# A change to a kernel

A Trainium2 kernel in Tile for eight cores. Each change is traced through the code before it is run; then its result is given, and at the end why.

## The inputs

From the reference program:

~~~python
kernel_name = 'mk_recurrent_d2_jaxref_r8_0ba7a1'
~~~

The reference program's inputs, by name, type and shape, before any split over the cores:

~~~text
L0_attn_x: bfloat16 [4, 256, 512]
L0_attn_wq: bfloat16 [512, 512]
L0_attn_wk: bfloat16 [512, 512]
L0_attn_wv: bfloat16 [512, 512]
L0_attn_wo: bfloat16 [512, 512]
L0_ffn_gate_w: bfloat16 [8, 512]
L0_ffn_gate_b: bfloat16 [8]
L0_ffn_expert_w: bfloat16 [8, 512, 512]
L0_ffn_expert_b: bfloat16 [8, 512]
L1_attn_w_qkv: bfloat16 [768, 512]
L1_attn_b_qkv: bfloat16 [768]
L1_attn_w_dense: bfloat16 [512, 512]
L1_attn_b_dense: bfloat16 [512]
L1_ffn_router_w: bfloat16 [4, 512]
L1_ffn_A: bfloat16 [4, 16, 512]
L1_ffn_B: bfloat16 [4, 512, 16]
~~~

## The kernel

This version passes the check below. Lines that stand in the diff are not repeated here, as marked.

~~~python
import numpy as np
import ml_dtypes
import concourse.bass as bass
from concourse import mybir
from concourse.libnrt import (
    PhysicalAddress,
    get_dma_mask_from_physical,
    logical_to_physical_core_id,
)
F32 = mybir.dt.float32
BF = mybir.dt.bfloat16
H = mybir.dt.float16
U32 = mybir.dt.uint32
ALU = mybir.AluOpType
ACTF = mybir.ActivationFunctionType
AX = mybir.AxisListType
# ... lines 17 to 55 stand in the diff
    me = arm.logical
    rank = me % 8
    dst = me - rank + (rank ^ 1)
    ps, pd = _phys(arm, me), _phys(arm, dst)
    return PhysicalAddress.from_phys(pd), get_dma_mask_from_physical(ps, pd)
def _phys(arm, logical):
    return logical_to_physical_core_id(logical, arm.node_id_4, trn_type="TRN2")
def kernel(tc, ins, outs):
    nc = tc.nc
    v, s, g, te, sy = nc.vector, nc.scalar, nc.gpsimd, nc.tensor, nc.sync
    tab_np, cst_np = _tables()
    tab_d = nc.inline_tensor(tab_np, name="tab_d")
    cst_d = nc.inline_tensor(cst_np, name="cst_d")
# ... lines 69 to 249 stand in the diff
            te.transpose(psg[:, c, :], gw[:, c * 128 : (c + 1) * 128], cst[0:12, 0:12])
        v.tensor_copy(gT[:], psg[:])
        psl = psB.tile([128, 2, 8], F32, name="psb")
        for c in range(4):
# ... lines 254 to 260 stand in the diff
        v.tensor_tensor(lg[:], psl[:, 0, :], t8[:], op=ALU.subtract)
        v.scalar_tensor_tensor(lg[:], lg[:], rs0[:], gb[:], op0=ALU.mult, op1=ALU.add)
        def top(lg):
            m8 = wk.tile([128, 8], F32, name="m8")
            i8 = wk.tile([128, 8], U32, name="i8")
            f8 = wk.tile([128, 8], F32, name="f8")
            v.max(m8[:], lg)
            v.max_index(i8[:], m8[:], lg)
            v.tensor_copy(f8[:], i8[:])
            return m8, f8
# ... lines 271 to 381 stand in the diff
        v.tensor_tensor(df[:, 0:1], m8[:, 1:2], m8[:, 0:1], op=ALU.subtract)
        s.activation(df[:, 1:2], df[:, 0:1], ACTF.Exp)
        v.tensor_scalar(df[:, 2:3], df[:, 1:2], 1.0, None, op0=ALU.add)
        v.reciprocal(df[:, 3:4], df[:, 2:3])
        g4 = wk.tile([128, 2, 4], F32, name="g4")
        v.tensor_scalar(df[:, 2:3], df[:, 3:4], 4.0, None, op0=ALU.mult)
        v.tensor_scalar(g4[:, 0, :], iota8[:, 0:4], f8[:, 1:2], df[:, 1:2], op0=ALU.is_equal, op1=ALU.mult)
        v.scalar_tensor_tensor(g4[:, 1, :], iota8[:, 0:4], f8[:, 0:1], g4[:, 0, :], op0=ALU.is_equal, op1=ALU.add)
# ... lines 390 to 408 stand in the diff
~~~

## The check

Each version is built for the chip and then run in the instruction-level simulator with its race detector on. The run must end, and the outputs must be finite and agree with the reference within bounds. A version can fail by a data race, a semaphore race, a deadlock, NaN or inf, wrong values, a read of memory that it has not written, or a refusal by the build. The simulator fills memory that was never written with NaN and refuses most reads of bytes that still belong to an earlier tile. Tile gives a tile its slot at its first write; tiles of one tag take their slots in the order in which the code first writes them, while other ready work may be reordered; a deadlock over slots is found when the kernel is built.

## Change 1, to the kernel above

~~~diff
--- before.py
+++ after.py
@@ -17,39 +17,38 @@
 NEG = -1.0e30
 EPS = 1e-5
 def input_shard_spec():
-    return {"L0_attn_x": (("core_a", "core_b"), None, None)}
+    return {
+        "L0_attn_x": (("core_a", "core_b"), None, None),
+        "L0_attn_wq": ("hbm", None),
+        "L0_attn_wk": ("hbm", None),
+        "L0_attn_wv": ("hbm", None),
+        "L1_attn_w_qkv": ("hbm", None),
+        "L1_attn_b_qkv": ("hbm",),
+    }
 def _tables():
-    pos = np.arange(256)
-    th = pos.astype(np.float32)
+    p = np.arange(128)
+    th = np.arange(256).astype(np.float32)
     inv = (1.0 / np.float32(1e6) ** (np.arange(0, 16, 2, dtype=np.float32) / np.float32(16))).astype(np.float32)
     fr = (th[:, None] * inv[None, :]).astype(np.float32)
     emb = np.concatenate([fr, fr], -1)
     c1, s1 = np.cos(emb), np.sin(emb)
     s1 = np.concatenate([-s1[:, :8], s1[:, 8:]], -1)
     c0, s0 = np.cos(th), np.sin(th)
-    tab = np.zeros((8, 128, 48), np.float32)
-    p = np.arange(128)
-    for pid in range(8):
-        h = pid & 1
-        own = np.arange(128) + 128 * h
-        oth = np.arange(128) + 128 * (1 - h)
-        t = tab[pid]
-        t[:, 0], t[:, 1], t[:, 2] = c0[own], s0[own], -s0[own]
-        t[:, 3], t[:, 4], t[:, 5] = c0[oth], s0[oth], -s0[oth]
-        t[:, 6] = NEG if h == 0 else 0.0
-        even = ((p % 32) < 16).astype(np.float32)
-        t[:, 7], t[:, 8] = 0.25 * even, 0.25 * (1 - even)
-        t[:, 9], t[:, 10] = even / 16, (1 - even) / 16
-        t[:, 11] = -0.5
-        t[:, 16:32] = c1[own]
-        t[:, 32:48] = s1[own]
-    tab = tab.reshape(8 * 128, 48)
+    tab = np.zeros((128, 80), np.float32)
+    even = ((p % 32) < 16).astype(np.float32)
+    for b in range(2):
+        r = p + 128 * b
+        tab[:, 3 * b], tab[:, 3 * b + 1], tab[:, 3 * b + 2] = c0[r], s0[r], -s0[r]
+        tab[:, 16 + 16 * b : 32 + 16 * b] = c1[r]
+        tab[:, 48 + 16 * b : 64 + 16 * b] = s1[r]
+    tab[:, 6], tab[:, 7] = 0.25 * even, 0.25 * (1 - even)
+    tab[:, 8], tab[:, 9] = even / 16, (1 - even) / 16
     cst = np.zeros((128, 648), np.float32)
     cst[:, 0:128] = np.eye(128)
     cst[:, 128:256] = np.where(p[None, :] > p[:, None], NEG, 0)
     cst[:, 256:384] = np.where(p[:, None] > p[None, :], NEG, 0)
-    cst[0::32, 384:640] = -1
-    cst[1::32, 512:640] = 1
+    cst[0::32, 384:512] = -1
+    cst[1::32, 512:640] = -1
     cst[:, 640:648] = np.arange(8)[None, :]
     return tab, cst.astype(ml_dtypes.bfloat16)
 def _pair_target(arm):
@@ -69,181 +68,252 @@
     x = ins["L0_attn_x"]
     out = outs[0]
     groups = [list(range(8))]
-    pid = sy.partition_id()
-    half = pid % 2
+    ENG = mybir.EngineType
     with (
         tc.sbuf_pool(name="one", bufs=1) as one,
         tc.sbuf_pool(name="wk", bufs=2) as wk,
-        tc.psum_pool(name="psA", bufs=2) as psA,
-        tc.psum_pool(name="psB", bufs=3) as psB,
+        tc.psum_pool(name="psA", bufs=5) as psA,
+        tc.psum_pool(name="psB", bufs=1) as psB,
+        tc.psum_pool(name="psO", bufs=1) as psO,
         tc.psum_pool(name="psY", bufs=1) as psY,
     ):
         xt = [one.tile([128, 512], BF, name=f"x{b}") for b in range(2)]
-        sy.dma_start(out=xt[0][:], in_=x[0, bass.ds(half * 128, 128), :])
-        sy.dma_start(out=xt[1][:], in_=x[0, bass.ds(128 - half * 128, 128), :])
-        tab = one.tile([128, 48], F32, name="tab")
-        sy.dma_start(out=tab[:], in_=tab_d[bass.ds(pid * 128, 128), :])
+        sy.dma_start(out=xt[0][:], in_=x[0, 0:128, :])
+        s.dma_start(out=xt[1][:], in_=x[0, 128:256, :])
         cst = one.tile([128, 648], BF, name="cst")
         s.dma_start(out=cst[:], in_=cst_d[:, :])
+        tab = one.tile([128, 80], F32, name="tab")
+        s.dma_start(out=tab[:], in_=tab_d[:, :])
         def wT(name, src, rows):
             t = one.tile([128, 4, rows], BF, name=name)
             sy.dma_start_transpose(out=t[:], in_=src)
             return t
-        wkT = wT("wkT", ins["L0_attn_wk"][:, :], 512)
-        wqT = wT("wqT", ins["L0_attn_wq"][:, :], 512)
-        wvT = wT("wvT", ins["L0_attn_wv"][:, :], 512)
-        xTo = wT("xTo", xt[0][:], 128)
+        wkT = wT("wkT", ins["L0_attn_wk"][:, :], 256)
+        wqT = wT("wqT", ins["L0_attn_wq"][:, :], 256)
+        wvT = wT("wvT", ins["L0_attn_wv"][:, :], 256)
+        half = sy.partition_id() % 2
+        xo_ = one.tile([128, 512], BF, name="xown")
+        sy.dma_start(out=xo_[:], in_=x[0, bass.ds(half * 128, 128), :])
+        xTo = wT("xTo", xo_[:], 128)
         ewT = [wT(f"ewT{e}", ins["L0_ffn_expert_w"][e, :, :], 512) for e in range(8)]
         woT = wT("woT", ins["L0_attn_wo"][:, :], 512)
-        wqkvT = wT("wqkvT", ins["L1_attn_w_qkv"][:, :], 768)
+        wqkvT = wT("wqkvT", ins["L1_attn_w_qkv"][:, :], 384)
         aT = wT("aT", ins["L1_ffn_A"][:, :, :].flatten_outer_dims(), 64)
+        wdT = wT("wdT", ins["L1_attn_w_dense"][:, :], 512)
         gw = one.tile([12, 512], BF, name="gw")
-        g.dma_start(out=gw[0:8, :], in_=ins["L0_ffn_gate_w"][:, :])
-        g.dma_start(out=gw[8:12, :], in_=ins["L1_ffn_router_w"][:, :])
         gb = one.tile([128, 8], BF, name="gb")
-        g.dma_start(out=gb[:], in_=ins["L0_ffn_gate_b"][:].unsqueeze(0).to_broadcast([128, 8]))
         eb = one.tile([8, 512], BF, name="eb")
-        g.dma_start(out=eb[:], in_=ins["L0_ffn_expert_b"][:, :])
-        bq = one.tile([1, 768], BF, name="bq")
-        g.dma_start(out=bq[:], in_=ins["L1_attn_b_qkv"][:].unsqueeze(0))
+        bq = one.tile([1, 384], BF, name="bq")
         bd = one.tile([1, 512], BF, name="bd")
-        g.dma_start(out=bd[:], in_=ins["L1_attn_b_dense"][:].unsqueeze(0))
         bn = one.tile([128, 4, 4, 16], BF, name="bn")
+        s.dma_start(out=gw[0:8, :], in_=ins["L0_ffn_gate_w"][:, :])
+        s.dma_start(out=gw[8:12, :], in_=ins["L1_ffn_router_w"][:, :])
+        s.dma_start(out=gb[:], in_=ins["L0_ffn_gate_b"][:].unsqueeze(0).to_broadcast([128, 8]))
+        s.dma_start(out=eb[:], in_=ins["L0_ffn_expert_b"][:, :])
+        sy.dma_start(out=bq[:], in_=ins["L1_attn_b_qkv"][:].unsqueeze(0))
+        sy.dma_start(out=bd[:], in_=ins["L1_attn_b_dense"][:].unsqueeze(0))
         for e in range(4):
-            g.dma_start(out=bn[:, :, e, :], in_=ins["L1_ffn_B"][e, :, :].rearrange("(o p) r -> p o r", p=128))
-        wdn = one.tile([128, 4, 512], BF, name="wdn")
-        s.dma_start(out=wdn[:], in_=ins["L1_attn_w_dense"][:, :].rearrange("(o p) c -> p o c", p=128))
+            sy.dma_start(out=bn[:, :, e, :], in_=ins["L1_ffn_B"][e, :, :].rearrange("(o p) r -> p o r", p=128))
         idb = cst[:, 0:128]
         triS, triT = cst[:, 128:256], cst[:, 256:384]
-        sel = cst[:, 384:640].rearrange("p (b k) -> p b k", b=2)
+        sel = cst[:, 384:640].rearrange("p (e k) -> p e k", e=2)
         idh = one.tile([128, 128], H, name="idh")
         v.tensor_copy(idh[:], idb)
-        iota8 = one.tile([128, 8], F32, name="iota8")
-        v.tensor_copy(iota8[:], cst[:, 640:648])
-        onesb = one.tile([128, 128], BF, name="onesb")
-        v.memset(onesb[:], 1.0)
-        onesz = one.tile([128, 2, 32], BF, name="onesz")
-        v.memset(onesz[:], 0.0)
-        v.memset(onesz[:, 0, 0:16], 1.0)
-        v.memset(onesz[:, 1, 16:32], 1.0)
-        om = tab[:, 6:7]
-        mpads = []
-        for i in range(2):
-            t = one.tile([128, 2, 4, 32], BF, name=f"mpad{i}")
-            g.memset(t[:], 0.0)
-            v.tensor_copy(t[:, :, :, 1], om.unsqueeze(2).to_broadcast([128, 2, 4]))
-            mpads.append(t)
+        mhalf = one.tile([128, 1], F32, name="mhalf")
+        v.memset(mhalf[:], -0.5)
         def layernorm(src, name):
             st = wk.tile([128, 6], F32, name="st")
             mv = one.tile([128, 2], F32, name="mv" + name)
             v.bn_stats(st[:], src)
             v.bn_aggr(mv[:], st[:])
+            rs = one.tile([128, 1], F32, name="rs" + name)
             ve = wk.tile([128, 1], F32, name="ve")
-            rs = one.tile([128, 1], F32, name="rs" + name)
             v.tensor_scalar(ve[:], mv[:, 1:2], EPS, None, op0=ALU.add)
-            g.tensor_tensor(rs[:], ve[:], tab[:, 11:12], op=ALU.pow)
+            g.tensor_tensor(rs[:], ve[:], mhalf[:], op=ALU.pow)
+            return mv, rs
+        def normed(src, mv, rs, name):
             xn = one.tile([128, 512], H, name="xn" + name)
             v.tensor_scalar(xn[:], src, mv[:, 0:1], rs[:], op0=ALU.subtract, op1=ALU.mult)
-            return xn, mv, rs
-        def transpose4(dst, src, ident, dt, copy):
-            ps = psB.tile([128, 4, 128], dt, name="psb")
+            return xn
+        def transpose4(dst, src, copy):
+            ps = psA.tile([128, 4, 128], H, name="psa")
             for c in range(4):
-                te.transpose(ps[:, c, :], src[:, c * 128 : (c + 1) * 128], ident)
+                te.transpose(ps[:, c, :], src[:, c * 128 : (c + 1) * 128], idh[:])
             copy(dst, ps[:])
         def vcopy(d, a):
             v.tensor_copy(d, a)
         def scopy(d, a):
             s.activation(d, a, ACTF.Copy)
+        ms = tc.manual_schedule(engines={ENG.PE})
+        ms.__enter__()
         xnT = one.tile([128, 4, 2, 128], H, name="xnT")
-        ln = []
+        stats = [layernorm(xt[b][:], f"0{b}") for b in range(2)]
         for b in range(2):
-            r = layernorm(xt[b][:], f"0{b}")
-            ln.append(r)
-            transpose4(xnT[:, :, b, :], r[0][:], idh[:], H, scopy)
-        def proj(w, b, cols=512):
-            ps = psB.tile([128, 512], F32, name="psb")
-            for c in range(4):
-                te.matmul(ps[:], lhsT=xnT[:, c, b, :], rhs=w[:, c, :], start=c == 0, stop=c == 3)
+            xn = normed(xt[b][:], *stats[b], f"0{b}")
+            transpose4(xnT[:, :, b, :], xn[:], scopy)
+        iota8 = one.tile([128, 8], F32, name="iota8")
+        g.tensor_copy(iota8[:], cst[:, 640:648])
+        onesb = one.tile([128, 128], BF, name="onesb")
+        g.memset(onesb[:], 1.0)
+        mpad = one.tile([128, 2, 2, 4, 32], BF, name="mpad")
+        g.memset(mpad[:], 0.0)
+        va0 = one.tile([128, 2, 16, 17], H, name="va0")
+        g.memset(va0[:, :, :, 16:17], 1.0)
+        va1 = one.tile([128, 2, 4, 17], H, name="va1")
+        g.memset(va1[:, :, :, 16:17], 1.0)
+        def proj(w):
+            ps = psA.tile([128, 2, 256], F32, name="psa")
+            for b in range(2):
+                for c in range(4):
+                    te.matmul(ps[:, b, :], lhsT=xnT[:, c, b, :], rhs=w[:, c, :], start=c == 0, stop=c == 3, skip_group_check=True)
             return ps
-        def rope0(ps, b):
-            a = wk.tile([128, 256, 2], F32, name="ra")
-            o = wk.tile([128, 256, 2], H, name="ro")
-            pv = ps[:].rearrange("p (n t) -> p n t", t=2)
-            s.activation(a[:], pv, ACTF.Copy, scale=tab[:, 3 * b : 3 * b + 1])
-            v.scalar_tensor_tensor(o[:, :, 0], pv[:, :, 1], tab[:, 3 * b + 2 : 3 * b + 3], a[:, :, 0], op0=ALU.mult, op1=ALU.add)
-            v.scalar_tensor_tensor(o[:, :, 1], pv[:, :, 0], tab[:, 3 * b + 1 : 3 * b + 2], a[:, :, 1], op0=ALU.mult, op1=ALU.add)
-            return o[:].rearrange("p n t -> p (n t)")
-        kT = one.tile([128, 4, 2, 128], H, name="kT0")
-        qz = one.tile([128, 4, 2, 128], H, name="qz0")
-        def make_qz(dst, src, mcol):
-            ps = psB.tile([128, 4, 128], H, name="psb")
-            for c in range(4):
-                te.transpose(ps[:, c, :], src[:, c * 128 : (c + 1) * 128], idh[:])
-            v.tensor_scalar(dst[:, :, 0, :], ps[:], tab[:, mcol : mcol + 1], None, op0=ALU.mult)
-            s.activation(dst[:, :, 1, :], ps[:], ACTF.Copy, scale=tab[:, mcol + 1 : mcol + 2])
-        for b in range(2):
-            kr = rope0(proj(wkT, b), b)
-            transpose4(kT[:, :, b, :], kr, idh[:], H, vcopy)
-        qr = rope0(proj(wqT, 0), 0)
-        make_qz(qz, qr, 7)
-        vz = []
-        for b in range(2):
-            t = one.tile([128, 16, 2, 32], H, name=f"vz0{b}")
-            g.memset(t[:], 0.0)
-            ps = proj(wvT, b)
-            pv = ps[:].rearrange("p (n e d) -> p n e d", e=2, d=16)
-            s.activation(t[:, :, 0, 0:16], pv[:, :, 0, :], ACTF.Copy)
-            v.tensor_copy(t[:, :, 1, 16:32], pv[:, :, 1, :])
-            vz.append(t)
-        def attention(name, qz, kt_of, vz_of):
-            ctxT = one.tile([128, 4, 128], H, name="ctxT" + name)
-            for j in range(4):
-                mp = mpads[j % 2]
-                for h in range(2):
-                    pS = psA.tile([128, 2, 2, 2, 128], F32, name="psa")
-                    for gi in range(2):
-                        gg = 2 * h + gi
-                        r = slice(32 * gg, 32 * gg + 32)
-                        te.matmul(pS[:, gi, :, 0, :], lhsT=idb, rhs=triS.unsqueeze(1).to_broadcast([128, 2, 128]), start=True, stop=False, skip_group_check=True)
-                        for e in range(2):
-                            te.matmul(pS[:, gi, e, :, :], lhsT=qz[r, j, e, :], rhs=kt_of(j)[r, :, :], start=False, stop=True, skip_group_check=True)
-                    mx = wk.tile([128, 2, 2, 2], F32, name="mx")
-                    v.tensor_reduce(mx[:], pS[:], axis=AX.X, op=ALU.max)
-                    v.scalar_tensor_tensor(
-                        mp[:, :, 2 * h : 2 * h + 2, 0].rearrange("p e g -> p g e"),
-                        mx[:, :, :, 1], om, mx[:, :, :, 0], op0=ALU.add, op1=ALU.max)
+        def rope0(ps, name):
+            o = one.tile([128, 2, 128, 2], H, name=name)
+            for b in range(2):
+                a = wk.tile([128, 128, 2], F32, name="ra")
+                pv = ps[:, b, :].rearrange("p (n t) -> p n t", t=2)
+                s.activation(a[:], pv, ACTF.Copy, scale=tab[:, 3 * b : 3 * b + 1])
+                v.scalar_tensor_tensor(o[:, b, :, 0], pv[:, :, 1], tab[:, 3 * b + 2 : 3 * b + 3], a[:, :, 0], op0=ALU.mult, op1=ALU.add)
+                v.scalar_tensor_tensor(o[:, b, :, 1], pv[:, :, 0], tab[:, 3 * b + 1 : 3 * b + 2], a[:, :, 1], op0=ALU.mult, op1=ALU.add)
+            return o[:].rearrange("p b n t -> p b (n t)")
+        def make_kT(src, name):
+            ps = psA.tile([128, 2, 2, 128], H, name="psa")
+            for b in range(2):
+                for j in range(2):
+                    te.transpose(ps[:, j, b, :], src[:, b, j * 128 : (j + 1) * 128], idh[:])
+            kT = one.tile([128, 2, 2, 128], H, name=name)
+            scopy(kT[:], ps[:])
+            return kT
+        def make_qz(src, mcol, name):
+            ps = psA.tile([128, 2, 2, 128], H, name="psa")
+            for b in range(2):
+                for j in range(2):
+                    te.transpose(ps[:, j, b, :], src[:, b, j * 128 : (j + 1) * 128], idh[:])
+            qz = one.tile([128, 2, 2, 2, 128], H, name=name)
+            v.tensor_scalar(qz[:, :, 0, :, :], ps[:], tab[:, mcol : mcol + 1], None, op0=ALU.mult)
+            s.activation(qz[:, :, 1, :, :], ps[:], ACTF.Copy, scale=tab[:, mcol + 1 : mcol + 2])
+            return qz
+        psk = proj(wkT)
+        psq = proj(wqT)
+        kr = rope0(psk, "kr0")
+        psv = proj(wvT)
+        qr = rope0(psq, "qr0")
+        kT0 = make_kT(kr, "kT0")
+        qz0 = make_qz(qr, 6, "qz0")
+        scopy(va0[:, :, :, 0:16], psv[:].rearrange("p b (h d) -> p b h d", d=16))
+        def attention(name, kT, qz, va_of, fill):
+            ctx = one.tile([128, 2, 256], H, name="ctx" + name)
+            ctxT = one.tile([128, 2, 2, 128], H, name="ctxT" + name)
+            mT = one.tile([128, 2, 2, 128], BF, name="mT" + name)
+            rows = [slice(32 * i, 32 * i + 32) for i in range(4)]
+            pts = {}
+            def bank():
+                return psA.tile([128, 2, 2, 128], F32, name="psa")
+            def s_b0(gp):
+                ps = [bank(), bank()]
+                for p in range(2):
+                    te.matmul(ps[p][:].rearrange("a b c k -> a (b c) k"), lhsT=idb, rhs=triS.unsqueeze(1).to_broadcast([128, 4, 128]), start=True, stop=False, skip_group_check=True)
+                for j in range(2):
+                    for e in range(2):
+                        for p in range(2):
+                            r = rows[2 * gp + p]
+                            te.matmul(ps[p][:, j, e, :], lhsT=qz[r, j, e, 0, :], rhs=kT[r, j, 0, :], start=False, stop=True, skip_group_check=True)
+                for p in range(2):
+                    v.tensor_reduce(mpad[:, :, 0, 2 * gp + p, 0:2], ps[p][:], axis=AX.X, op=ALU.max)
+            def s_b1(j, gp):
+                ps = [bank(), bank()]
+                for p in range(2):
+                    te.matmul(ps[p][:, :, 1, :], lhsT=idb, rhs=triS.unsqueeze(1).to_broadcast([128, 2, 128]), start=True, stop=False, skip_group_check=True)
+                for e in range(2):
+                    for p in range(2):
+                        r = rows[2 * gp + p]
+                        te.matmul(ps[p][:, e, 0, :], lhsT=qz[r, j, e, 1, :], rhs=kT[r, j, 0, :], start=True, stop=True, skip_group_check=True)
+                        te.matmul(ps[p][:, e, 1, :], lhsT=qz[r, j, e, 1, :], rhs=kT[r, j, 1, :], start=False, stop=True, skip_group_check=True)
+                for p in range(2):
+                    v.tensor_reduce(mpad[:, j, 1, 2 * gp + p, 0:2], ps[p][:].rearrange("a e b k -> a e (b k)"), axis=AX.X, op=ALU.max)
+            def m_t(j):
                 pm = psB.tile([128, 2, 128], BF, name="psb")
+                for b in range(2):
+                    te.transpose(pm[:, b, :], mpad[:, j, b, :, :].rearrange("p g r -> p (g r)"), idb)
+                scopy(mT[:, j, :, :], pm[:])
+            def t_k1(gp):
+                ps = [bank(), bank()]
+                for p in range(2):
+                    te.matmul(ps[p][:].rearrange("a b c k -> a (b c) k"), lhsT=idb, rhs=triT.unsqueeze(1).to_broadcast([128, 4, 128]), start=True, stop=False, skip_group_check=True)
+                for j in range(2):
+                    for p in range(2):
+                        r = rows[2 * gp + p]
+                        te.matmul(ps[p][:, j, :, :], lhsT=kT[r, j, 1, :], rhs=qz[r, j, :, 1, :], start=False, stop=False, skip_group_check=True)
                 for e in range(2):
-                    te.transpose(pm[:, e, :], mp[:, e, :, :].rearrange("p g r -> p (g r)"), idb)
-                mT = wk.tile([128, 2, 128], BF, name="mT")
-                v.tensor_copy(mT[:], pm[:])
-                pO = psB.tile([128, 2, 128], F32, name="psb")
-                pts = []
-                for h in range(2):
-                    pT = psA.tile([128, 2, 2, 2, 128], F32, name="psa")
-                    for gi in range(2):
-                        gg = 2 * h + gi
-                        r = slice(32 * gg, 32 * gg + 32)
-                        te.matmul(pT[:, gi, 0, :, :], lhsT=idb, rhs=triT.unsqueeze(1).to_broadcast([128, 2, 128]), start=True, stop=False, skip_group_check=True)
-                        for bk in range(2):
-                            te.matmul(pT[:, gi, bk, :, :], lhsT=kt_of(j)[r, bk, :], rhs=qz[r, j, :, :], start=False, stop=False, skip_group_check=True)
-                            te.matmul(pT[:, gi, bk, :, :], lhsT=sel[r, bk, :], rhs=mT[r, :, :], start=False, stop=True, skip_group_check=True)
-                    pt = wk.tile([128, 2, 2, 2, 128], BF, name=f"pt{h}")
-                    s.activation(pt[:], pT[:], ACTF.Exp)
-                    pts.append(pt)
-                for w in range(2):
-                    for h in range(2):
-                        for gi in range(2):
-                            gg = 2 * h + gi
-                            r = slice(32 * gg, 32 * gg + 32)
-                            for i, (bk, e) in enumerate([(0, 0), (0, 1), (1, 0), (1, 1)]):
-                                lh = vz_of(bk, j, gg, e) if w == 0 else onesz[:, e, :]
-                                te.matmul(pO[r, w, :], lhsT=lh, rhs=pts[h][:, gi, bk, e, :], start=(i == 0 and w == 0), stop=i == 3, skip_group_check=True, tile_position=(0, 32 * gg))
-                rec = wk.tile([128, 128], F32, name="rec")
-                v.reciprocal(rec[:], pO[:, 1, :])
-                v.tensor_tensor(ctxT[:, j, :], pO[:, 0, :], rec[:], op=ALU.mult)
+                    for p in range(2):
+                        r = rows[2 * gp + p]
+                        te.matmul(ps[p][:, :, e, :], lhsT=sel[r, e, :], rhs=mT[r, :, 1, :], start=False, stop=True, skip_group_check=True)
+                for p in range(2):
+                    pt = wk.tile([128, 2, 2, 128], BF, name=f"pt1{2 * gp + p}")
+                    s.activation(pt[:], ps[p][:], ACTF.Exp)
+                    pts[1, 2 * gp + p] = pt
+            def t_k0(j, gp):
+                ps = [bank(), bank()]
+                for p in range(2):
+                    te.matmul(ps[p][:, :, 0, :], lhsT=idb, rhs=triT.unsqueeze(1).to_broadcast([128, 2, 128]), start=True, stop=False, skip_group_check=True)
+                for e in range(2):
+                    for p in range(2):
+                        r = rows[2 * gp + p]
+                        te.matmul(ps[p][:, e, 0, :], lhsT=kT[r, j, 0, :], rhs=qz[r, j, e, 0, :], start=False, stop=False, skip_group_check=True)
+                        te.matmul(ps[p][:, e, 1, :], lhsT=kT[r, j, 0, :], rhs=qz[r, j, e, 1, :], start=True, stop=False, skip_group_check=True)
+                for e in range(2):
+                    for p in range(2):
+                        r = rows[2 * gp + p]
+                        te.matmul(ps[p][:, e, :, :], lhsT=sel[r, e, :], rhs=mT[r, j, :, :], start=False, stop=True, skip_group_check=True)
+                for p in range(2):
+                    gg = 2 * gp + p
+                    pt = wk.tile([128, 2, 2, 128], BF, name=f"pt0{gg}")
+                    s.activation(pt[:], ps[p][:], ACTF.Exp)
+                    pts[j, 0, gg] = pt
+            def pv(j):
+                po = psO.tile([128, 2, 8, 17], F32, name="pso")
+                for gg in range(4):
+                    for e in range(2):
+                        h = 2 * gg + e
+                        te.matmul(po[:, 0, h, :], lhsT=pts[j, 0, gg][:, e, 0, :], rhs=va_of(0, 8 * j + h), start=True, stop=True, skip_group_check=True)
+                        te.matmul(po[:, 1, h, :], lhsT=pts[j, 0, gg][:, e, 1, :], rhs=va_of(0, 8 * j + h), start=True, stop=False, skip_group_check=True)
+                        te.matmul(po[:, 1, h, :], lhsT=pts[1, gg][:, j, e, :], rhs=va_of(1, 8 * j + h), start=False, stop=True, skip_group_check=True)
+                rec = wk.tile([128, 2, 8], F32, name="rec")
+                v.reciprocal(rec[:], po[:, :, :, 16])
+                for b in range(2):
+                    v.tensor_tensor(ctx[:, b, j * 128 : (j + 1) * 128].rearrange("p (h d) -> p h d", d=16), po[:, b, :, 0:16], rec[:, b, :].unsqueeze(2).to_broadcast([128, 8, 16]), op=ALU.mult)
+            def ctx_t(j):
+                pc = psB.tile([128, 2, 128], H, name="psb")
+                for b in range(2):
+                    te.transpose(pc[:, b, :], ctx[:, b, j * 128 : (j + 1) * 128], idh[:])
+                scopy(ctxT[:, :, j, :], pc[:])
+            s_b0(0)
+            s_b0(1)
+            s_b1(0, 0)
+            s_b1(0, 1)
+            fill(2)
+            s_b1(1, 0)
+            m_t(0)
+            t_k0(0, 0)
+            fill(4)
+            s_b1(1, 1)
+            t_k0(0, 1)
+            fill(4)
+            m_t(1)
+            t_k1(0)
+            fill(4)
+            t_k1(1)
+            fill(4)
+            t_k0(1, 0)
+            pv(0)
+            fill(3)
+            t_k0(1, 1)
+            ctx_t(0)
+            fill(7)
+            pv(1)
+            fill(40)
+            ctx_t(1)
             return ctxT
-        ctx0 = attention("0", qz, lambda j: kT[:, j, :, :], lambda bk, j, gg, e: vz[bk][:, 4 * j + gg, e, :])
         gT = one.tile([128, 4, 12], BF, name="gT")
         psg = psB.tile([128, 4, 12], BF, name="psb")
         for c in range(4):
@@ -254,7 +324,7 @@
             te.matmul(psl[:, 0, :], lhsT=xTo[:, c, :], rhs=gT[:, c, 0:8], start=c == 0, stop=c == 3)
         for c in range(4):
             te.matmul(psl[:, 1, :], lhsT=onesb[:], rhs=gT[:, c, 0:8], start=c == 0, stop=c == 3)
-        mv0, rs0 = ln[0][1], ln[0][2]
+        mv0, rs0 = layernorm(xo_[:], "own")
         t8 = wk.tile([128, 8], F32, name="t8")
         v.tensor_scalar(t8[:], psl[:, 1, :], mv0[:, 0:1], None, op0=ALU.mult)
         lg = wk.tile([128, 8], F32, name="lg")
@@ -271,111 +341,84 @@
         _, f8 = top(lg[:])
         oh = one.tile([128, 8], BF, name="oh")
         v.tensor_scalar(oh[:], iota8[:], f8[:, 0:1], None, op0=ALU.is_equal)
-        pso = psB.tile([8, 128], BF, name="psb")
-        te.transpose(pso[:], oh[:], idb)
+        dg = one.tile([128, 8, 128], BF, name="dg")
+        g.tensor_tensor(dg[:], idb.unsqueeze(1).to_broadcast([128, 8, 128]), oh[:].unsqueeze(2).to_broadcast([128, 8, 128]), op=ALU.mult)
         ohT = one.tile([8, 128], BF, name="ohT")
-        v.tensor_copy(ohT[:], pso[:])
-        dg = one.tile([128, 8, 128], BF, name="dg")
-        v.tensor_tensor(dg[:], idb.unsqueeze(1).to_broadcast([128, 8, 128]), oh[:].unsqueeze(2).to_broadcast([128, 8, 128]), op=ALU.mult)
-        psd = psA.tile([128, 2, 4, 128], F32, name="psa")
-        for i in range(2):
-            te.matmul(psd[:, i, :, :], lhsT=onesb[:], rhs=dg[:, 4 * i : 4 * i + 4, :], start=True, stop=True)
         ohB = one.tile([128, 8, 128], H, name="ohB")
-        s.activation(ohB[:], psd[:].rearrange("p a b t -> p (a b) t"), ACTF.Copy)
         xe = one.tile([128, 8, 4, 128], H, name="xe")
-        for e in range(8):
-            g.tensor_tensor(xe[:, e, :, :], xnT[:, :, 0, :], ohB[:, e, :].unsqueeze(1).to_broadcast([128, 4, 128]), op=ALU.mult)
         psy = psY.tile([128, 512], F32, name="psy")
-        te.matmul(psy[:], lhsT=ohT[:], rhs=eb[:], start=True, stop=False)
-        for e in range(8):
-            for c in range(4):
-                te.matmul(psy[:], lhsT=xe[:, e, c, :], rhs=ewT[e][:, c, :], start=False, stop=(e == 7 and c == 3))
-        def gated(psy_ap, pss_ap, xin, xout, name):
+        hg = g.partition_id() % 2
+        def moe_steps():
+            pso = psB.tile([8, 128], BF, name="psb")
+            te.transpose(pso[:], oh[:], idb)
+            v.tensor_copy(ohT[:], pso[:])
+            for i in range(2):
+                psd = psB.tile([128, 4, 128], F32, name="psb")
+                te.matmul(psd[:], lhsT=onesb[:], rhs=dg[:, 4 * i : 4 * i + 4, :], start=True, stop=True)
+                scopy(ohB[:, 4 * i : 4 * i + 4, :], psd[:])
+                for e in range(4 * i, 4 * i + 4):
+                    g.tensor_tensor(xe[:, e, :, :].unsqueeze(2), xnT[:, :, bass.ds(hg, 1), :], ohB[:, e, :].unsqueeze(1).unsqueeze(1).to_broadcast([128, 4, 1, 128]), op=ALU.mult)
+                yield
+            te.matmul(psy[:], lhsT=ohT[:], rhs=eb[:], start=True, stop=False)
+            for e in range(8):
+                for c in range(4):
+                    te.matmul(psy[:], lhsT=xe[:, e, c, :], rhs=ewT[e][:, c, :], start=False, stop=(e == 7 and c == 3))
+                    yield
+        moe = moe_steps()
+        def fill(n):
+            for _ in range(n):
+                if next(moe, 0) == 0:
+                    break
+        cT0 = attention("0", kT0, qz0, lambda b, h: va0[:, b, h, :], fill)
+        def silu_u(ps, name):
             th = wk.tile([128, 512], F32, name="th")
-            s.activation(th[:], psy_ap, ACTF.Tanh, scale=0.5)
+            s.activation(th[:], ps, ACTF.Tanh, scale=0.5)
             u = wk.tile([128, 512], F32, name="u")
-            v.scalar_tensor_tensor(u[:], th[:], 1.0, psy_ap, op0=ALU.add, op1=ALU.mult)
-            w = wk.tile([128, 512], F32, name="w")
-            v.scalar_tensor_tensor(w[:], u[:], 0.5, pss_ap, op0=ALU.mult, op1=ALU.mult)
-            v.tensor_tensor(xout, w[:], xin, op=ALU.add)
-        pss = psB.tile([128, 512], F32, name="psb")
-        for c in range(4):
-            te.matmul(pss[:], lhsT=ctx0[:, c, :], rhs=woT[:, c, :], start=c == 0, stop=c == 3)
-        x1 = one.tile([128, 512], F32, name="x1")
-        gated(psy[:], pss[:], xt[0][:], x1[:], "0")
-        wdT = one.tile([128, 4, 512], BF, name="wdT")
-        wdp = one.tile([128, 4, 4, 8, 16], BF, name="wdp")
-        for j in range(4):
-            g.tensor_copy(wdp[:, :, j, :, :], wdn[:].rearrange("p o (k j d) -> p o k j d", j=4, d=16)[:, :, :, j, :])
-        for j in range(4):
-            ps = psB.tile([128, 512], BF, name="psb")
-            for ob in range(4):
-                src = wdp[:, ob, j, :, :].rearrange("p k d -> p (k d)")
-                te.transpose(ps[:, ob * 128 : (ob + 1) * 128], src, idb)
-            scopy(wdT[:, j, :], ps[:])
+            v.scalar_tensor_tensor(u[:], th[:], 1.0, ps, op0=ALU.add, op1=ALU.mult)
+            return u
+        u0 = silu_u(psy[:], "0")
+        cF = [one.tile([128, 4, 128], H, name=f"cF{i}") for i in range(2)]
+        xF = one.tile([128, 2, 4, 128], H, name="xF")
+        every = one.tile([128, 8, 512], BF, name="every")
+        g.tensor_copy(every[0:1, 0, 0:1], wdT[0:1, 0, 0:1])
+        g.tensor_copy(every[0:1, 0, 1:2], aT[0:1, 0, 0:1])
+        cc_cm = tc.collective(replica_groups=groups, shared_outs=[cF[0][:], cF[1][:], xF[:], every[:]], sems=4)
+        cc = cc_cm.__enter__()
+        def swap(k, dst_of, src_of, own_src_of):
+            sem = cc.sems[k]
+            for arm in tc.SwitchCoreId([ENG.Pool], n=512):
+                pa, mask = _pair_target(arm)
+                h = (arm.logical % 8) & 1
+                cc.remote_dma(dst_of(h), src_of(1 - h), remote_sem=sem, pid=pa.pnc, routing_id=pa.rid, dma_engine_mask=mask)
+                g.tensor_copy(dst_of(h), own_src_of(h))
+                cc.wait_inc(sem, bin(mask).count("1"), acquire=[dst_of(1 - h)])
+        swap(0, lambda h: cF[0][:, 2 * h : 2 * h + 2, :], lambda b: cT0[:, b, :, :], lambda b: cT0[:, b, :, :])
         psb_ = psB.tile([64, 512], BF, name="psb")
         for ob in range(4):
             te.transpose(psb_[:, ob * 128 : (ob + 1) * 128], bn[:, ob, :, :].rearrange("p e r -> p (e r)"), idb)
         bT = one.tile([64, 512], BF, name="bT")
         scopy(bT[:], psb_[:])
-        xn1, _, _ = layernorm(x1[:], "1")
+        pss = psA.tile([128, 512], F32, name="psa")
+        for c in range(4):
+            te.matmul(pss[:], lhsT=cF[0][:, c, :], rhs=woT[:, c, :], start=c == 0, stop=c == 3)
+        def gated(u, pss_ap, xin, xout):
+            w = wk.tile([128, 512], F32, name="w")
+            v.scalar_tensor_tensor(w[:], u[:], 0.5, pss_ap, op0=ALU.mult, op1=ALU.mult)
+            v.tensor_tensor(xout, w[:], xin, op=ALU.add)
+        x1 = one.tile([128, 512], F32, name="x1")
+        gated(u0, pss[:], xo_[:], x1[:])
+        mv1, rs1 = layernorm(x1[:], "1")
+        xn1 = normed(x1[:], mv1, rs1, "1")
         xn1T = one.tile([128, 4, 128], H, name="xn1T")
-        transpose4(xn1T[:], xn1[:], idh[:], H, vcopy)
-        wv4 = wqkvT[:].rearrange("p c (k m) -> p c k m", k=8)
-        bq4 = bq[:].rearrange("p (k m) -> p k m", k=8)
-        pskv = psB.tile([128, 8, 32], F32, name="psb")
-        for c in range(4):
-            te.matmul(pskv[:], lhsT=xn1T[:, c, :], rhs=wv4[:, c, :, 64:96], start=c == 0, stop=False)
-        te.matmul(pskv[:], lhsT=onesb[0:1, :], rhs=bq4[:, :, 64:96], start=False, stop=True)
-        psq = psB.tile([128, 8, 64], F32, name="psb")
-        for c in range(4):
-            te.matmul(psq[:], lhsT=xn1T[:, c, :], rhs=wv4[:, c, :, 0:64], start=c == 0, stop=False)
-        te.matmul(psq[:], lhsT=onesb[0:1, :], rhs=bq4[:, :, 0:64], start=False, stop=True)
-        kv = [one.tile([128, 2, 128], H, name=f"kv{i}") for i in range(2)]
-        c16, s16 = tab[:, 16:32], tab[:, 32:48]
-        def rope1(dst, src, n):
-            t1 = wk.tile([128, n, 16], H, name=f"r1_{n}")
-            t2 = wk.tile([128, n, 16], H, name=f"r2_{n}")
-            v.tensor_tensor(t1[:], src, c16.unsqueeze(1).to_broadcast([128, n, 16]), op=ALU.mult)
-            v.tensor_tensor(t2[:, :, 0:8], src[:, :, 8:16], s16[:, 0:8].unsqueeze(1).to_broadcast([128, n, 8]), op=ALU.mult)
-            v.tensor_tensor(t2[:, :, 8:16], src[:, :, 0:8], s16[:, 8:16].unsqueeze(1).to_broadcast([128, n, 8]), op=ALU.mult)
-            v.tensor_tensor(dst, t1[:], t2[:], op=ALU.add)
-        rope1(kv[0][:, 0, :].rearrange("p (k d) -> p k d", d=16), pskv[:, :, 0:16], 8)
-        s.activation(kv[0][:, 1, :].rearrange("p (k d) -> p k d", d=16), pskv[:, :, 16:32], ACTF.Copy)
-        every = one.tile([128, 8, 512], BF, name="every")
-        cc_cm = tc.collective(replica_groups=groups, shared_outs=[kv[1][:], every[:]], sems=2)
-        cc = cc_cm.__enter__()
-        if True:
-            for arm in tc.SwitchCoreId([mybir.EngineType.Pool], n=512):
-                pa, mask = _pair_target(arm)
-                cc.remote_dma(kv[1][:], kv[0][:], remote_sem=cc.sems[0], pid=pa.pnc, routing_id=pa.rid, dma_engine_mask=mask)
-                cc.wait_inc(cc.sems[0], bin(mask).count("1"), acquire=[kv[1][:]])
-        qr1 = one.tile([128, 4, 8, 16], H, name="qr1")
-        qtmp = one.tile([128, 32, 16], H, name="qtmp")
-        rope1(qtmp[:], psq[:].rearrange("p k (j d) -> p (k j) d", d=16), 32)
-        g.tensor_copy(qr1[:].rearrange("p j k d -> p k j d"), qtmp[:].rearrange("p (k j) d -> p k j d", j=4))
-        qz1 = one.tile([128, 4, 2, 128], H, name="qz1")
-        make_qz(qz1, qr1[:].rearrange("p j k d -> p (j k d)"), 9)
-        kT1 = one.tile([128, 2, 128], H, name="kT1")
-        vz1 = []
-        for b in range(2):
-            ps = psB.tile([128, 128], H, name="psb")
-            te.transpose(ps[:], kv[b][:, 0, :], idh[:])
-            v.tensor_copy(kT1[:, b, :], ps[:])
-            t = one.tile([128, 4, 2, 32], H, name=f"vz1{b}")
-            g.memset(t[:], 0.0)
-            vv = kv[b][:, 1, :].rearrange("p (n e d) -> p n e d", e=2, d=16)
-            g.tensor_copy(t[:, :, 0, 0:16], vv[:, :, 0, :])
-            g.tensor_copy(t[:, :, 1, 16:32], vv[:, :, 1, :])
-            vz1.append(t)
-        ctx1 = attention("1", qz1, lambda j: kT1[:], lambda bk, j, gg, e: vz1[bk][:, gg, e, :])
-        psr = psB.tile([128, 2, 64], F32, name="psb")
+        transpose4(xn1T[:], xn1[:], vcopy)
+        swap(1, lambda h: xF[:, h, :, :], lambda b: xn1T[:], lambda b: xn1T[:])
+        psr = psO.tile([128, 2, 64], F32, name="pso")
         for c in range(4):
             te.matmul(psr[:, 0, :], lhsT=xn1T[:, c, :], rhs=aT[:, c, :], start=c == 0, stop=c == 3)
         for c in range(4):
             te.matmul(psr[:, 1, 0:4], lhsT=xn1T[:, c, :], rhs=gT[:, c, 8:12], start=c == 0, stop=c == 3)
         lg4 = one.tile([128, 8], F32, name="lg4")
-        v.memset(lg4[:], -3.0e38)
+        g.memset(lg4[:], -3.0e38)
         v.tensor_copy(lg4[:, 0:4], psr[:, 1, 0:4])
         m8, f8 = top(lg4[:])
         df = wk.tile([128, 4], F32, name="df")
@@ -390,19 +433,56 @@
         v.tensor_scalar(g4[:, 0, :], g4[:, 1, :], df[:, 2:3], None, op0=ALU.mult)
         mid = wk.tile([128, 4, 16], BF, name="mid")
         v.tensor_tensor(mid[:], psr[:, 0, :].rearrange("p (e r) -> p e r", e=4), g4[:, 0, :].unsqueeze(2).to_broadcast([128, 4, 16]), op=ALU.mult)
-        psm = psB.tile([64, 128], BF, name="psb")
-        te.transpose(psm[:], mid[:].rearrange("p e r -> p (e r)"), idb)
         midT = wk.tile([64, 128], BF, name="midT")
-        v.tensor_copy(midT[:], psm[:])
+        def lora_steps():
+            psm = psB.tile([64, 128], BF, name="psb")
+            te.transpose(psm[:], mid[:].rearrange("p e r -> p (e r)"), idb)
+            v.tensor_copy(midT[:], psm[:])
+            yield
+            te.matmul(psd1[:], lhsT=midT[:], rhs=bT[:], start=True, stop=True)
+            yield
         psd1 = psY.tile([128, 512], F32, name="psy")
-        te.matmul(psd1[:], lhsT=midT[:], rhs=bT[:], start=True, stop=True)
-        pss1 = psB.tile([128, 512], F32, name="psb")
-        for c in range(4):
-            te.matmul(pss1[:], lhsT=ctx1[:, c, :], rhs=wdT[:, c, :], start=c == 0, stop=False)
-        te.matmul(pss1[:], lhsT=onesb[0:1, :], rhs=bd[:], start=False, stop=True)
+        kr1 = one.tile([128, 2, 256], H, name="kr1")
+        qr1 = one.tile([128, 2, 256], H, name="qr1")
+        pq = []
+        for b in range(2):
+            ps = psA.tile([128, 4, 6, 16], F32, name="psa")
+            pf = ps[:].rearrange("p k m d -> p (k m d)")
+            for c in range(4):
+                te.matmul(pf, lhsT=xF[:, b, c, :], rhs=wqkvT[:, c, :], start=c == 0, stop=False)
+            te.matmul(pf, lhsT=onesb[0:1, :], rhs=bq[:], start=False, stop=True)
+            pq.append(ps)
+        for b in range(2):
+            ps = pq[b]
+            c16, s16 = tab[:, 16 + 16 * b : 32 + 16 * b], tab[:, 48 + 16 * b : 64 + 16 * b]
+            def bc(a, n):
+                return a.unsqueeze(1).unsqueeze(1).to_broadcast([128, 4, 5, n])
+            t1 = wk.tile([128, 4, 5, 16], H, name="r1")
+            t2 = wk.tile([128, 4, 5, 16], H, name="r2")
+            v.tensor_tensor(t1[:], ps[:, :, 0:5, :], bc(c16, 16), op=ALU.mult)
+            v.tensor_tensor(t2[:, :, :, 0:8], ps[:, :, 0:5, 8:16], bc(s16[:, 0:8], 8), op=ALU.mult)
+            v.tensor_tensor(t2[:, :, :, 8:16], ps[:, :, 0:5, 0:8], bc(s16[:, 8:16], 8), op=ALU.mult)
+            v.tensor_tensor(qr1[:, b, :].rearrange("p (k i d) -> p k i d", k=4, d=16), t1[:, :, 0:4, :], t2[:, :, 0:4, :], op=ALU.add)
+            v.tensor_tensor(
+                kr1[:, b, :].rearrange("p (k i d) -> p k i d", k=4, d=16),
+                t1[:, :, 4:5, :].to_broadcast([128, 4, 4, 16]), t2[:, :, 4:5, :].to_broadcast([128, 4, 4, 16]), op=ALU.add)
+            s.activation(va1[:, b, :, 0:16], ps[:, :, 5, :], ACTF.Copy)
+        kT1 = make_kT(kr1, "kT1")
+        qz1 = make_qz(qr1, 8, "qz1")
+        lora = lora_steps()
+        def fill1(n):
+            next(lora, 0)
+        cT1 = attention("1", kT1, qz1, lambda b, h: va1[:, b, h // 4, :], fill1)
+        u1 = silu_u(psd1[:], "1")
+        swap(2, lambda h: cF[1][:, 2 * h : 2 * h + 2, :], lambda b: cT1[:, b, :, :], lambda b: cT1[:, b, :, :])
+        pss1 = psA.tile([128, 512], F32, name="psa")
+        te.matmul(pss1[:], lhsT=onesb[0:1, :], rhs=bd[:], start=True, stop=False)
+        for c in range(4):
+            te.matmul(pss1[:], lhsT=cF[1][:, c, :], rhs=wdT[:, c, :], start=False, stop=c == 3)
         xo = one.tile([128, 512], BF, name="xo")
-        gated(psd1[:], pss1[:], x1[:], xo[:], "1")
-        inc = cc.remote_dma_broadcast_einops(every[:], xo[:], remote_sem=cc.sems[1], repeat="R p f -> S p R f")
-        cc.wait_inc(cc.sems[1], inc, acquire=[every[:]])
+        gated(u1, pss1[:], x1[:], xo[:])
+        ms.__exit__(None, None, None)
+        inc = cc.remote_dma_broadcast_einops(every[:], xo[:], remote_sem=cc.sems[3], repeat="R p f -> S p R f")
+        cc.wait_inc(cc.sems[3], inc, acquire=[every[:]])
         cc_cm.__exit__(None, None, None)
         sy.dma_start(out=out[:, :, :].rearrange("b (h p) f -> p (b h) f", p=128), in_=every[:])
~~~

### Trace

1. Hunks in order.
- Shard spec and tables: five L0/L1 attention weights are split over `"hbm"`. `tab` becomes [128,80] and shared by all cores. `sel` columns become -1 in row 0 mod 32 (e=0) and row 1 mod 32 (e=1).
- Pools: psA 5, psB 1, psO 1, psY 1. Loads move queues, and the half's own rows arrive in `xown`.
- Attention is rewritten for two query blocks and half the heads: `s_b0`, `s_b1`, `m_t`, `t_k1`, `t_k0`, `pv`, `ctx_t`, with PE in manual order and MoE matmuls interleaved by `fill`.
- The MoE becomes a generator. `cF` and `xF` are exchanged by `swap` on sems 0 to 2, and the last broadcast is on sem 3.
- L1 qkv is computed for both blocks from `xF`; LoRA becomes a generator.

2. PSUM space. 5+1+1+1 = 8 banks, each tile at most 2 KiB: `[128,2,2,128]` F32 is 2048 bytes, `po` is 2·8·17·4 = 1088, a psA projection is 2·256·4 = 2048. Eight banks exist, so it fits.

3. Does a slot cycle arise in psA? `psk`, `psq`, `psv`, the `make_kT` tile and the `make_qz` tile are first written in that order: five slots. The rope reads free `psk` and `psq`, and `scopy(va0...)` frees `psv`, none of which needs a sixth bank. Attention then takes two banks at a time, released by the reduce or the `Exp`. No cycle shows.

4. psB with one buffer. `m_t(0)` writes `pm` and `scopy` releases it; the MoE's `pso` is released by `v.tensor_copy(ohT...)`; each `psd` by `scopy`. No psB tile needs another live one. MoE yields 2 + 32 = 34 times; fills are 2, 4, 4, 4, 4, 3, 7, 40, so it is drained before `silu_u(psy[:])`. In layer 1 the first `fill1` runs the `psm` transpose and the second writes `psd1`, after `u0` has read psY. These close.

5. Indices. `mpad[:, j, b, gg, 0:2]` holds maxima for e = 0, 1; the transpose puts them on rows 32gg and 32gg+1 of `mT`. `sel[r, e, :]` has -1 only on row e of each 32, so the product is minus that head's maximum. All other rows were zeroed by `g.memset(mpad[:], 0.0)`. Heads 8j + 2gg + e agree with the 32-row slices of `qz` and `kT`.

6. Accumulation bits, the place where the rewrite changes most. The Trainium skill's PSUM page says a matmul with the first flag clears the written-bits of the whole 2 KiB bank on the quadrants it writes, while one without it adds where the bit is set and overwrites where it is clear. Each `ps[p]` is exactly one bank, and all outputs here cover 128 partitions. So does any function raise `start=True` a second time while a sum in the bank is still open?

`s_b0`: one `start=True` for all 512 columns, then `start=False`. Sound. `t_k1`: one start over all columns, then only `start=False`. Sound.

`pv`: `po[:, 1, h, :]` starts and its second matmul follows at once; no start lies between. Earlier finished columns keep their data. Sound. `proj` finishes b=0 before b=1 starts. Sound.

7. `s_b1`. The triangle goes to `ps[p][:, :, 1, :]` with `start=True`. Then `ps[p][:, 0, 0, :]` has `start=True` and clears the bank's bits. `ps[p][:, 0, 1, :]` with `start=False` finds clear bits and overwrites the triangle. The same for e=1. The maximum is then over unmasked scores. That is a superset of the wanted keys, and a softmax shift by a larger finite number cancels, so this alone need not change the result.

8. `t_k0`, one p, in its PE order:
- triangle to `[:, :, 0, :]`, `start=True`: bits set for (e0,q0) and (e1,q0).
- (0,0), `start=False`: added, score plus mask.
- (0,1), `start=True, stop=False`: all bits of the bank cleared, then (0,1) set.
- (1,0), `start=False`: bit clear, so the score overwrites the mask.
- (1,1), `start=True`: all bits cleared, then only (1,1) set.
- sel for e=0 on `ps[p][:, 0, :, :]`, `start=False`: both columns clear, so -m overwrites the scores of (0,0) and (0,1).
- sel for e=1: (1,0) clear, overwritten with -m; (1,1) set, so score - m.

The `Exp` thus reads exp(-m) with no score and no causal mask in three of four quarters. This holds for j = 0 and 1, both gp, and both layers.

9. Could the clear be only of the addressed columns, which would make this sum right? The earlier, passing `attention` argues against it. There `pT[:, gi, 0, :, :]` got the only start of bank gi, and `pT[:, gi, 1, :, :]` was written with `start=False` in a bank that earlier trips had filled. It needed the first start to clear columns it did not write. `pO[r, 1, :]` needed the same. So the printed code relies on the wide clear, and the skill states it. `skip_group_check=True` removes a check and does not alter bits.

10. How do the wrong terms show? In block 0, even heads weight all 128 keys equally, future ones included: exp(-m) cancels in the reciprocal, so each row becomes a mean of V. m is finite, so with moderate scores no zero denominator arises; no NaN is expected. `ctx` goes through `cF[0]`, `woT` and the gate into `x1`, so the output moves.

11. Remaining places. `swap` gives each exchange its own semaphore; the local copy writes `dst_of(h)`, the peer writes `dst_of(1 - h)`: disjoint. The two copies into `every` from `wdT` and `aT` tie collective entry to the last transposes on the sync queue. `va0[..., 16:17]` is set to 1 and columns 0:16 by `scopy`. GpSimd touches SBUF only. `xe` is written per e on GpSimd before its matmul. How `manual_schedule` and `collective` treat these internally is not printed.

12. Weighing. The extra `start=True` in `t_k0` destroys scores on every schedule, since PE order is fixed and the operands are finite. No build refusal or race was found ahead of it. The remaining doubts are a loose bound hiding the attention error and a simulator clear narrower than the page states. The forecast is finite but wrong values.

Verdict before the run: it gives wrong values (chance of passing: 21 in 100).

### Result

The version produced NaN or inf.

~~~text
concourse.bass_interp.WorkerFailure: Worker process crashed during simulation: 1 (exit code 1), 4 (exit code 1)
Worker 1 raised bass_rust.NonfiniteError: rec_573 has 1968 nonfinite elements, 12.01171875%
(The other workers' errors are in this exception's `raised`, and on stderr.)
~~~

## Trying a fix

Step 8 found this fault, and step 7 its sibling in `s_b1`. Worker 1 reports 1968 nonfinite elements, 12.01171875%, in `rec_573`. `rec` is the reciprocal of `po[:, :, :, 16]`; where `exp(-m)` underflows that sum is zero, against step 10. The shifts from `s_b1` can underflow it too.

~~~diff
--- before.py
+++ after.py
@@ -228,5 +228,5 @@
                     for p in range(2):
                         r = rows[2 * gp + p]
-                        te.matmul(ps[p][:, e, 0, :], lhsT=qz[r, j, e, 1, :], rhs=kT[r, j, 0, :], start=True, stop=True, skip_group_check=True)
+                        te.matmul(ps[p][:, e, 0, :], lhsT=qz[r, j, e, 1, :], rhs=kT[r, j, 0, :], start=False, stop=True, skip_group_check=True)
                         te.matmul(ps[p][:, e, 1, :], lhsT=qz[r, j, e, 1, :], rhs=kT[r, j, 1, :], start=False, stop=True, skip_group_check=True)
                 for p in range(2):
@@ -261,5 +261,5 @@
                         r = rows[2 * gp + p]
                         te.matmul(ps[p][:, e, 0, :], lhsT=kT[r, j, 0, :], rhs=qz[r, j, e, 0, :], start=False, stop=False, skip_group_check=True)
-                        te.matmul(ps[p][:, e, 1, :], lhsT=kT[r, j, 0, :], rhs=qz[r, j, e, 1, :], start=True, stop=False, skip_group_check=True)
+                        te.matmul(ps[p][:, e, 1, :], lhsT=kT[r, j, 0, :], rhs=qz[r, j, e, 1, :], start=False, stop=False, skip_group_check=True)
                 for e in range(2):
                     for p in range(2):
~~~

Each bank now has one start, on its triangle. It leaves the other columns' bits clear, so their first scores overwrite, while masked columns add. Every row's causal maximum then contributes a term near one, so its denominator is positive. Tiles, slots and PE order do not change. The remaining risk is a later fault that the early stop hid, in the `swap` exchanges or layer 1; that keeps the chance well below certainty. Chance of passing: 77 in 100.

The patched version passed the check.

The run confirms that the two restored `start=False` flags suffice in the simulator; the patched version was not run on a chip. It does not separate the `s_b1` hunk from the `t_k0` hunk, nor show that `rec_573` held inf. One printed `rec` tile has 128·2·8 = 2048 elements; the reported 12.01171875% is 1968 out of 16384, which is 128·8·16, the size of the view `rec[:, b, :].unsqueeze(2).to_broadcast([128, 8, 16])` that `pv` reads. The patch cures the fault and gives up no overlap or part of the change. The cause says "that sum is zero" too broadly: in block 1 of `po`, the `pts[1, gg]` terms are added to it as well.

## Why change 1 failed

The deciding rule is the one from the Trainium skill's PSUM page that step 6 names: a first-flag matmul clears written-bits for the whole bank on the quadrants it writes, not only for its output columns. Before the change, each bank of `pS` and `pT` took a single start, on its triangle, so no score or mask lost its bit. On a chip (not run) the same page's measured rule destroys the scores too, with no error raised.

The trace in hindsight. Steps 6 to 9 reached the fault; step 10 chose the wrong symptom. It said "with moderate scores no zero denominator arises", but nothing printed bounds the scores. Once the score is lost, exp(-m) has no term near 1 to hold up the sum, and the next reader is a bare `v.reciprocal`. That makes NaN or inf a possible first failure, ahead of any comparison with the reference.

Step 7 made the same slip: a shift by a larger finite number cancels only while the allowed terms do not underflow. A future key's score well above every allowed one can leave zeros even in quarter (1,1).

Step 10 also named only even heads in block 0. By step 8's own list (1,0) is overwritten as well, so every head's block 0 is wrong. Step 12's finite but wrong values inherited the unproved bound. The patched version passed with both functions mended, so the run does not tell how much each contributed to the nonfinite elements.

To carry over. When a rewrite splits matmuls within one PSUM bank, follow the written-bits through every `start=True` in issue order. If a softmax loses its score or its true maximum, test the denominator for underflow to zero before forecasting finite wrong values.
